# A change to a kernel

A Trainium2 kernel in Tile. Each change is traced through the code before it is run; then its result is given, and at the end why.

## The inputs

From the reference program:

~~~python
kernel_name = 'mk_sandwich_d1_jaxref_r8_cf1b76'
~~~

The reference program's inputs, by name, type and shape:

~~~text
L0_attn_x: float32 [16, 256, 256]
L0_attn_W_Q: float32 [16, 256, 128]
L0_attn_W_K: float32 [16, 256, 128]
L0_attn_W_V: float32 [16, 256, 128]
L0_attn_W_O: float32 [16, 128, 256]
L0_attn_b_Q: float32 [16, 128]
L0_attn_b_K: float32 [16, 128]
L0_attn_b_V: float32 [16, 128]
L0_attn_b_O: float32 [256]
L0_ffn_gate_W_packed: int32 [2048, 128]
L0_ffn_gate_scales: float32 [2048, 8]
L0_ffn_up_W_packed: int32 [2048, 128]
L0_ffn_up_scales: float32 [2048, 8]
L0_ffn_down_W_packed: int32 [256, 1024]
L0_ffn_down_scales: float32 [256, 64]
~~~

## The kernel

This version passes the check below. Parts that the changes do not touch are left out, as marked.

~~~python
import math
from collections import deque
from contextlib import ExitStack
import concourse.bass as bass
import concourse.tile as tile
from concourse import mybir
from concourse._compat import with_exitstack
from concourse.masks import make_identity
# ... lines 9 to 14 stand in the diff
P = 128
NT = B * S
TB = 512
NBLK = NT // TB
NG = 8
BIG = 1.0e30
EPS = 1e-5
@with_exitstack
def kernel_body(
    ctx: ExitStack,
    tc: tile.TileContext,
    x: bass.AP,
    wq: bass.AP,
    wk: bass.AP,
    wv: bass.AP,
    wo: bass.AP,
    bq: bass.AP,
# ... lines 32 to 41 left out
):
    nc = tc.nc
    qscale = -1.0 / math.sqrt(E)
    const = ctx.enter_context(tc.tile_pool(name="const", bufs=1))
    wp = ctx.enter_context(tc.tile_pool(name="w", bufs=2))
    work = ctx.enter_context(tc.tile_pool(name="work", bufs=2))
    small = ctx.enter_context(tc.tile_pool(name="small", bufs=3))
    dram = ctx.enter_context(tc.tile_pool(name="dram", bufs=1, space=bass.MemoryType.DRAM))
    ps = ctx.enter_context(tc.tile_pool(name="ps", bufs=1, space=bass.MemoryType.PSUM))
    def f(ap):
        return ap.bitcast(F32)
    ident = const.tile([P, P], F32, name="ident")
    make_identity(nc, ident)
# ... lines 55 to 57 left out
        out=mask[:, P:], in_=mask[:, P:], pattern=[[-1, P]],
        compare_op=ALU.is_ge, fill=BIG, base=0, channel_multiplier=1,
    )
    mhalf = const.tile([P, 4], F32, name="mhalf")
    nc.gpsimd.memset(mhalf, -0.5)
    bqk = const.tile([P, 3, H], F32, name="bqk")
    bqs = const.tile([P, H], F32, name="bqs")
    boT = const.tile([P, 2], F32, name="boT")
    x1d = dram.tile([NT, D], F32, name="x1d")
    XT = {}
    ready = set()
    queue = [None]
    def dma(dst, src):
        if queue[0] is None:
            queue[0] = nc.sync.dma_start(dst, src).ins
            return
# ... lines 74 to 87 stand in the diff
            ins = op(dst, *args, **kw)
        last[ins.ins.engine] = ins.ins
# ... lines 90 to 110 stand in the diff
        return False
    def add(jobs, job):
        jobs.append([job, 0])
    def overdue(time):
# ... lines 115 to 127 stand in the diff
                if jobs is not splits:
                    for e in range(2):
                        credit[e] -= spent[e] - before[e]
    def finish(jobs):
        while jobs:
            step(jobs, True)
            overdue(now[0] + 2)
    def await_(found, key, jobs):
        while key not in found:
            step(jobs, True)
    def half(t, b, hf):
        r = b * TB + hf * S
        return t[r : r + S, :].rearrange("(t p) d -> p t d", p=P)
    def ln_stats(srcs):
        n = len(srcs)
        st = small.tile([P, 4, 6], F32, tag="st", name="st")
        mv = small.tile([P, 4, 2], F32, tag="mv", name="mv")
        rs = small.tile([P, 4], F32, tag="rs", name="rs")
        for t in range(n):
            run(nc.vector.bn_stats, st[:, t, :], srcs[t])
            if t % 2:
                yield
        for t in range(n):
            run(nc.vector.bn_aggr, mv[:, t, :], st[:, t, :])
        run(nc.vector.tensor_scalar, rs[:, :n], mv[:, :n, 1], EPS, None, ALU.add)
        run(nc.gpsimd.tensor_tensor, rs[:, :n], rs[:, :n], mhalf[:, :n], ALU.pow)
        yield
        return mv, rs
    def pairs_of_h(ap, out):
        return ap.rearrange("p (two h) -> p two h" if out else "p (h two) -> p two h", two=2)
    def ln_apply(dst, src, mv, rs, t):
        spent[1] += D
# ... lines 160 to 169 stand in the diff
        return xs
    def wide(name):
        return work.tile([P, 4, D], F32, tag="wide", name=name, bufs=4)
    def spread(hop, tr):
        to = hop.rearrange("(k j) a n -> a j k n", k=4)
        for a in range(4):
            dma(to[a], tr[32 * a : 32 * (a + 1)])
    def turn_tokens(hop, xn):
        tr = wide("xtr").rearrange("p a b -> p (a b)").rearrange("p (k m i) -> p k m i", k=4, m=8)
        for kt in range(2):
            run(
                nc.vector.transpose,
                tr[:, :, 4 * kt : 4 * kt + 4, :].rearrange("p k t i -> p t k i"),
                xn[:, :, kt * P : (kt + 1) * P].rearrange("p t (k j) -> p t k j", k=4),
            )
            yield 1 + kt
        spread(hop, tr.rearrange("p k m i -> p k (m i)"))
        yield -3
    def split_tokens(key, hop):
        xr = wide("xr")
        dma(xr, hop)
        yield -5
        xr = xr.rearrange("p a (m i) -> p m a i", m=8)
        xt = work.tile([P, 2, 2, TB], F32R, tag="xT", name="xT", bufs=4)
        for kt in range(2):
            src = xr[:, 4 * kt : 4 * kt + 4]
            hi, lo = (xt[:, h, kt, :].rearrange("p (t a i) -> p t a i", t=4, a=4) for h in range(2))
            run(nc.scalar.copy, hi, src)
            run(nc.gpsimd.tensor_tensor, lo, src, f(hi), ALU.subtract)
            yield
        XT[key] = xt
        ready.add(key)
    def ln1(b):
        xs = [x_load(x, b, hf) for hf in range(2)]
        yield -4
        mv, rs = yield from ln_stats([xs[hf][:, t, :] for hf in range(2) for t in range(2)])
        xn = wide("xn")
        for t in range(4):
            ln_apply(xn[:, t, :], xs[t // 2][:, t % 2, :], mv, rs, t)
            yield
# ... lines 210 to 245 stand in the diff
    def w_raw(g, n):
        src = {"q": wq, "k": wk, "v": wv, "o": wo}[n]
        raw = work.tile([P, 512], F32, tag="raw", name=f"raw{n}", bufs=6)
        dma(raw, src[g])
        RAW[g, n] = raw
    def w_tile(n):
        return wp.tile([P, 2, 1024 if n == "v" else 512], F32R, tag=f"w{n}", name=f"w{n}", bufs=2)
    def w_view(w):
        return w.rearrange("p s (k c) -> p s k c", k=2)
    HALF = {}
    def w_split(p, n):
        raw = RAW.pop((p, n)).rearrange("p (k c) -> p k c", k=2)
        key, done = p, True
        if n == "v":
            key, done = p // 2, p % 2
            w = HALF.pop(key) if done else w_tile(n)
            if not done:
                HALF[key] = w
            wv_ = w_view(w)[:, :, :, (p % 2) * 256 : (p % 2 + 1) * 256]
        else:
            w = w_tile(n)
            wv_ = w_view(w)
        c = qscale if n == "q" else 1.0
        run(nc.scalar.activation, wv_[:, 0], raw, AF.Copy, scale=c)
        if n in "vo":
            run(nc.gpsimd.tensor_tensor, wv_[:, 1], raw, f(wv_[:, 0]), ALU.subtract)
        else:
            run(nc.vector.scalar_tensor_tensor, wv_[:, 1], raw, c, f(wv_[:, 0]), ALU.mult, ALU.subtract)
        ahead = p + (2 if n == "v" else 1)
        if ahead < NG:
            w_raw(ahead, n)
        if done:
            W[key, n] = w_view(w)
            late.append((now[0] + 2, w_keep, (key, n, w)))
# ... lines 280 to 282 left out
    def split(p, n):
        w_split(p, n)
        yield
# ... lines 286 to 301 left out
    MOVING_LAST = ((0, 0), (1, 0), (0, 1))
    STATIONARY_LAST = ((0, 0), (0, 1), (1, 0))
    def mm3(o, terms, passes=STATIONARY_LAST, start=True, stop=True, shared=False):
        todo = [(lhs(a), rhs(c)) for lhs, rhs in terms for a, c in passes]
        for i, (lhs, rhs) in enumerate(todo):
            run(
                nc.tensor.matmul, o, lhs, rhs, start=start and i == 0, stop=stop and i == len(todo) - 1, skip_group_check=shared
            )
    units = [(b, g, j) for b in range(NBLK) for g in range(NG) for j in range(2)]
    N = len(units)
    pairs = [(b, g) for b in range(NBLK) for g in range(NG)]
    Q, K, V, PR, TR, HOP, PT, PH, Z, PO = {}, {}, {}, {}, {}, {}, {}, {}, {}, {}
    def st_qk(i):
        b, g, j = units[i]
        h = 2 * g + j
        await_(ready, (1, b), urgent)
        await_(W, (i // 2, "k"), splits)
        await_(W, (i // 2, "q"), splits)
        xt = XT[1, b]
        wk_, wq_ = W[i // 2, "k"], W[i // 2, "q"]
        cols = slice(j * E, (j + 1) * E)
        pk = ps.tile([P, TB], F32, tag="pk", name="pk")
        mm3(pk, [(lambda a, kt=kt: wk_[:, a, kt, cols], lambda c, kt=kt: xt[:, c, kt, :]) for kt in range(2)], MOVING_LAST)
        kh = work.tile([P, TB], F32R, tag="kh", name="kh")
        kl = work.tile([P, TB], F32R, tag="kl", name="kl")
        kr = work.tile([P, 2, P], F32, tag="kr", name="kr")
        bias = bqk[:, 1, h : h + 1]
        run(nc.scalar.activation, kh, pk, AF.Identity, bias=bias)
        run(nc.scalar.activation, kr, pk.rearrange("p (a c) -> p a c", a=2)[:, :, 0:P], AF.Identity, bias=bias)
        run(nc.vector.scalar_tensor_tensor, kl, pk, bias, f(kh), ALU.add, ALU.subtract)
        K[i] = (kh, kl, kr)
        pq = ps.tile([P, TB], F32, tag="pq", name="pq")
        mm3(pq, [(lambda a, kt=kt: wq_[:, a, kt, cols], lambda c, kt=kt: xt[:, c, kt, :]) for kt in range(2)], MOVING_LAST)
        qh = work.tile([P, 2, P], F32R, tag="qh", name="qh")
        ql = work.tile([P, 2, P], F32R, tag="ql", name="ql")
        qr = work.tile([P, 2, P], F32, tag="qr", name="qr")
# ... lines 338 to 345 stand in the diff
        await_(W, (w, "v"), splits)
        xt, wt = XT[1, w // (NG // 2)], W[w, "v"]
        pv = ps.tile([P, 4 * E], F32, tag="pv", name="pv")
        tok = slice(bi * S + hf * P, bi * S + hf * P + P)
        mm3(pv, [(lambda a, kt=kt: xt[:, a, kt, tok], lambda c, kt=kt: wt[:, c, kt, :]) for kt in range(2)])
        if hf == 0:
            if bi == 0:
                V[w] = [
# ... lines 354 to 363 stand in the diff
        pr = work.tile([P, 3, 2, P], F32, tag="pr", name="pr")
        mn = small.tile([P, 2, 2], F32, tag="mn", name="mn")
        sm = small.tile([P, 2, 2], F32, tag="sm", name="sm")
        rc = small.tile([P, 2, 2], F32, tag="rc", name="rc")
        parts = ((0, slice(0, 1)), (1, slice(1, 3)))
        scb = []
        for bi in range(2):
            sc = ps.tile([P, 3 * P], F32, tag="sc", name="sc", bufs=2)
            ks = slice(bi * S, (bi + 1) * S)
            run(nc.tensor.matmul, sc[:, 0:P], qr[:, bi, :], kr[:, bi, :], start=True, stop=True)
            mm3(sc[:, P:], [(lambda a: (qh, ql)[a][:, bi, :], lambda c: (kh, kl)[c][:, ks])])
            for q, cs in ((0, slice(0, P)), (1, slice(P, 3 * P))):
                run(
                    nc.vector.tensor_tensor_reduce,
                    sc[:, cs], sc[:, cs], mask[:, 2 * P - (cs.stop - cs.start) :], scale=1.0, scalar=3.0e38,
                    op0=ALU.add, op1=ALU.min, accum_out=mn[:, bi, q : q + 1],
                )
# ... lines 381 to 395 stand in the diff
                    ALU.mult, ALU.mult,
                )
        PR[u] = pr
# ... lines 399 to 410 stand in the diff
        spread(HOP[u], TR.pop(u).rearrange("p k m i -> p k (m i)"))
    def st_b(u):
        pt = work.tile([P, 4, 6, 32], F32, tag="pt", name="pt")
        dma(pt.rearrange("p a m i -> p a (m i)"), HOP.pop(u))
        PT[u] = pt
    def st_p(u):
        pt = PT.pop(u).rearrange("p a m i -> p m a i")
        ph = work.tile([P, 2, 2, P], F32R, tag="ph", name="ph")
# ... lines 419 to 427 stand in the diff
        ph, pl, pd = PH.pop(u)
        vh, vl, vr = V[u // 4]
        e = slice(u % 4 * E, (u % 4 + 1) * E)
        pz = ps.tile([P, TB], F32, tag="pz", name="pz")
        for bi in range(2):
            o = pz[:, bi * S : (bi + 1) * S]
            mm3(o, [(lambda a: (vh, vl)[a][:, bi, e], lambda c: (ph, pl)[c][:, :, bi, :])], MOVING_LAST, stop=False)
            run(nc.tensor.matmul, o[:, P:], vr[:, bi, e], pd[:, bi, :], start=False, stop=True)
# ... lines 436 to 443 stand in the diff
        await_(W, (p, "o"), splits)
        w = W[p, "o"]
        z = [Z[2 * p + j] for j in range(2)]
        if g == 0:
            PO[b, dh] = ps.tile([P, TB], F32, tag=f"po{dh}", name="po")
        po = PO[b, dh]
        cols = slice(dh * P, (dh + 1) * P)
        mm3(
            po, [(lambda a, j=j: w[:, a, j, cols], lambda c, j=j: z[j][c]) for j in range(2)], MOVING_LAST,
            start=g == 0, stop=g == NG - 1, shared=True,
        )
# ... lines 455 to 461 stand in the diff
        return wide("oback").rearrange("p a b -> p (a b)").rearrange("p (a h t j) -> p a h t j", a=4, h=2, t=4)
    def back(tr, dh, src):
        return run(
            nc.vector.transpose, tr[:, :, dh].rearrange("p a t j -> p t a j"),
            src.rearrange("p (t a j) -> p t a j", t=4, a=4),
        )
    def back_load(tr):
        hop = dram.tile([P, 4, 2 * P], F32, tag="ohop", name="ohop", bufs=2)
        spread(hop, tr.rearrange("p a h t j -> p a (h t j)"))
        yield -3
        o = wide("o")
        dma(o, hop)
        yield -5
        o = o.rearrange("p k (h t j) -> p t h k j", h=2, t=4)
        return [o[:, t] for t in range(4)]
    def cols4(ap):
        return ap.rearrange("p (h k j) -> p h k j", h=2, k=4)
    HOP2 = {}
    def mid(b, oT):
        tr = back_tile()
        for dh in range(2):
            back(tr, dh, oT[:, dh])
            yield 1 + dh
        o = yield from back_load(tr)
        xs = [x_load(x, b, hf) for hf in range(2)]
        xt = [xs[t // 2][:, t % 2, :] for t in range(4)]
        mv, rs = yield from ln_stats(o)
        att = wide("att")
        for t in range(4):
            ln_apply(cols4(att[:, t, :]), o[t], mv, rs, t)
            yield
        for hf in range(2):
            run(nc.gpsimd.tensor_tensor, xs[hf], xs[hf], att[:, 2 * hf : 2 * hf + 2, :], ALU.add)
            yield
        mv, rs = yield from ln_stats(xt)
        for hf in range(2):
            dma(half(x1d, b, hf), xs[hf])
        xn = wide("xn")
        for t in range(4):
            ln_apply(pairs_of_h(xn[:, t, :], True), pairs_of_h(xt[t], False), mv, rs, t)
            yield
        HOP2[b] = dram.tile([P, 4, 2 * P], F32, name=f"xhop{b}")
        yield from turn_tokens(HOP2[b], xn)
        ready.add((0, b))
# ... lines 506 to 526 stand in the diff
        if then:
# ... lines 528 to 613 stand in the diff
        nb = ln_shift(mv, rs, 4)
        yield
        fa = wide("fa")
        for t in range(4):
# ... lines 618 to 624 stand in the diff
    def end_now(b, oT, tags):
        fa = wide("fa")
        for hf in range(2):
# ... lines 628 to 668 stand in the diff
        odd = i % 2 == 1
        if p >= 0 and not odd and p < len(pairs):
            b, g = pairs[p]
            if g == 0 and b + 1 < NBLK:
                add(urgent, ln1(b + 1))
            if b == 0 and g == 7:
                pieces = [(fg, n) for fg in range(NG) for n in "gud"]
# ... lines 676 to 683 stand in the diff
            st_o(p - 1, i % 2)
        slot()
        if i + 4 < N:
            st_qk(i + 4)
        if 0 <= i + 3 < N:
            st_t(i + 3)
        if 0 <= i < N:
            st_z(i)
        if i + 4 < N:
            st_v(i + 4)
        if 0 <= i + 2 < N:
            st_b(i + 2)
        if 0 <= i + 3 < N:
            st_w(i + 3)
        for pn, n in ((p + 1, "o"), (p + 5, "v")) if odd else ((p + 3, "k"), (p + 3, "q")):
            if pn > {"o": -1, "v": 2}.get(n, 0):
                w_get(pn, n)
# ... lines 701 to 735 stand in the diff
    import numpy as np
    import concourse.bacc as bacc
    from concourse.bass_utils import run_bass_kernel_spmd
    a = {n.removeprefix("L0_"): np.asarray(v) for n, v in inputs.items()}
    def heads(w):
        return w.reshape(NG, 2, 2, P, E).transpose(0, 3, 2, 1, 4).reshape(NG, P, 512)
    def rows(w):
        return w.reshape(NG, P, 2, P).transpose(0, 3, 2, 1).reshape(NG, P, 256)
    def row_scales(s):
        return s.reshape(NG, P, 2, 8).transpose(0, 3, 2, 1).reshape(NG, 8, 256)
    laid = {
        "x": a["attn_x"].reshape(NT, D),
        "wq": heads(a["attn_W_Q"]),
        "wk": heads(a["attn_W_K"]),
        "wv": heads(a["attn_W_V"]),
        "wo": a["attn_W_O"].reshape(NG, 2, E, D).transpose(0, 2, 1, 3).reshape(NG, P, 512),
# ... lines 752 to 763 left out
    arrays, args = {}, []
# ... lines 765 to 768 left out
    for i, (shape, dtype) in enumerate(_OUTS):
# ... lines 770 to 775 left out
~~~

## The check

Each version is built for the chip and then run in the instruction-level simulator with its race detector on. The run must end, and the outputs must be finite and agree with the reference within bounds. A version can fail by a data race, a semaphore race, a deadlock, NaN or inf, wrong values, a read of memory that it has not written, or a refusal by the build. The simulator fills memory that was never written with NaN and refuses most reads of bytes that still belong to an earlier tile. Tile gives a tile its slot at its first write; tiles of one tag take their slots in the order in which the code first writes them, while other ready work may be reordered; a deadlock over slots is found when the kernel is built.

## Change 1, to the kernel above

~~~diff
--- before.py
+++ after.py
@@ -9,6 +9,7 @@
 F32 = mybir.dt.float32
 F32R = mybir.dt.float32r
 I32 = mybir.dt.int32
+BF16 = mybir.dt.bfloat16
 AF = mybir.ActivationFunctionType
 ALU = mybir.AluOpType
 B, S, D, H, E, FF = 16, 256, 256, 16, 128, 2048
@@ -74,14 +75,13 @@
         with tc.issue_after(queue[0]):
             queue[0] = nc.sync.dma_start(dst, src).ins
     last = {}
-    strict = [False]
     spent = [0, 0]
     def run(op, dst, *args, **kw):
         if op.__self__ in (nc.vector, nc.gpsimd):
             cols = max(math.prod(ap.shape[1:]) for ap in (dst, args[0]))
+            if op == nc.vector.tensor_scalar:
+                cols //= 2
             spent[op.__self__ is nc.gpsimd] += 100 + cols
-        if not strict[0]:
-            return op(dst, *args, **kw)
         with ExitStack() as behind:
             for m in last.values():
                 behind.enter_context(tc.issue_after(m))
@@ -90,21 +90,14 @@
         return ins
     urgent, behind, splits, idle = deque(), deque(), deque(), deque()
     now = [0]
-    marks = {}
     late = deque()
-    def front(ins):
-        marks[ins.ins.engine] = ins.ins
     def step(jobs, force=False):
         while jobs and (force or jobs[0][1] <= now[0]):
-            with ExitStack() as after:
-                if not strict[0]:
-                    for m in marks.values():
-                        after.enter_context(tc.issue_after(m))
-                try:
-                    wait = next(jobs[0][0]) or 1
-                except StopIteration:
-                    jobs.popleft()
-                    continue
+            try:
+                wait = next(jobs[0][0]) or 1
+            except StopIteration:
+                jobs.popleft()
+                continue
             jobs[0][1] = now[0] + abs(wait)
             if wait > 0:
                 return True
@@ -115,13 +108,13 @@
         while late and late[0][0] <= time:
             _, do, args = late.popleft()
             do(*args)
-    share = [480, 480]
+    share = [480, 560]
     credit = [0, 0]
     def slot():
         now[0] += 1
         overdue(now[0])
         for e in range(2):
-            credit[e] = min(credit[e] + share[e], 2 * share[e])
+            credit[e] = min(credit[e] + share[e], 4 * share[e])
         for jobs in (urgent, splits, behind, idle):
             before = list(spent)
             if (jobs is splits or min(credit) > 0) and step(jobs):
@@ -160,10 +153,10 @@
         run(nc.gpsimd.tensor_scalar, dst, src, mv[:, t, 0:1], rs[:, t : t + 1], ALU.subtract, ALU.mult)
     def ln_shift(mv, rs, n):
         nb = small.tile([P, 4], F32, tag="nb", name="nb")
-        nc.vector.scalar_tensor_tensor(nb[:, :n], mv[:, :n, 0], -1.0, rs[:, :n], ALU.mult, ALU.mult)
+        run(nc.vector.scalar_tensor_tensor, nb[:, :n], mv[:, :n, 0], -1.0, rs[:, :n], ALU.mult, ALU.mult)
         return nb
     def ln_apply_act(dst, src, nb, rs, t):
-        nc.scalar.activation(dst, src, AF.Identity, bias=nb[:, t : t + 1], scale=rs[:, t : t + 1])
+        run(nc.scalar.activation, dst, src, AF.Identity, bias=nb[:, t : t + 1], scale=rs[:, t : t + 1])
     def x_load(src, b, hf):
         xs = work.tile([P, 2, D], F32, tag="xs", name="xs", bufs=4)
         dma(xs, half(src, b, hf))
@@ -210,36 +203,38 @@
         hop = dram.tile([P, 4, 2 * P], F32, tag="xhop", name="xhop", bufs=2)
         yield from turn_tokens(hop, xn)
         yield from split_tokens((1, b), hop)
-    def to_xT(b, hf, xn, tag):
-        tp = ps.tile([P, 2, S], F32, tag=tag, name="tpx")
-        for kt in range(2):
-            for t in range(2):
-                nc.tensor.transpose(
-                    tp[:, kt, t * P : (t + 1) * P], xn[:, t, kt * P : (kt + 1) * P], ident
-                )
-        if hf == 0:
-            XT[1, b] = work.tile([P, 2, 2, TB], F32R, tag="xT", name="xT", bufs=4)
-        cols = slice(hf * S, (hf + 1) * S)
-        hi, lo = XT[1, b][:, 0, :, cols], XT[1, b][:, 1, :, cols]
-        nc.scalar.copy(hi, tp)
-        return nc.vector.tensor_tensor(lo, tp, f(hi), ALU.subtract)
-    def ln1_now(b):
-        xs = [x_load(x, b, hf) for hf in range(2)]
-        yield
-        mvrs = [None, None]
+    def first_tokens():
+        xs = [x_load(x, 0, hf) for hf in range(2)]
+        yield
+        stats = []
         for hf in range(2):
-            mvrs[hf] = yield from ln_stats([xs[hf][:, t, :] for t in range(2)])
+            stats.append((yield from ln_stats([xs[hf][:, t, :] for t in range(2)])))
+        w_split(0, "k")
         xn = wide("xn")
+        nb = ln_shift(*stats[1], 2)
+        for t in range(2):
+            mv, rs = stats[0]
+            run(
+                nc.vector.tensor_scalar,
+                xn[:, t, :], xs[0][:, t, :], mv[:, t, 0:1], rs[:, t : t + 1], ALU.subtract, ALU.mult,
+            )
+        for t in range(2):
+            ln_apply_act(xn[:, 2 + t, :], xs[1][:, t, :], nb, stats[1][1], t)
+        w_split(0, "q")
+        xt = XT[1, 0] = work.tile([P, 2, 2, TB], F32R, tag="xT", name="xT", bufs=4)
         for hf in range(2):
-            for t in range(2):
-                mv, rs = mvrs[hf]
-                nc.vector.tensor_scalar(
-                    xn[:, 2 * hf + t, :], xs[hf][:, t, :], mv[:, t, 0:1], rs[:, t : t + 1], ALU.subtract, ALU.mult
-                )
-        w_split(0, "k")
-        for hf in range(2):
-            front(to_xT(b, hf, xn[:, 2 * hf : 2 * hf + 2, :], ("pk", "pq")[hf]))
-        ready.add((1, b))
+            tp = ps.tile([P, 2, S], F32, tag=("pk", "pq")[hf], name="tpx")
+            for kt in range(2):
+                for t in range(2):
+                    run(
+                        nc.tensor.transpose,
+                        tp[:, kt, t * P : (t + 1) * P], xn[:, 2 * hf + t, kt * P : (kt + 1) * P], ident,
+                    )
+            cols = slice(hf * S, (hf + 1) * S)
+            hi, lo = xt[:, 0, :, cols], xt[:, 1, :, cols]
+            run(nc.scalar.copy, hi, tp)
+            run(nc.vector.tensor_tensor, lo, tp, f(hi), ALU.subtract)
+        ready.add((1, 0))
     W = {}
     RAW = {}
     WD = {}
@@ -338,8 +333,8 @@
         bias = bqs[:, h : h + 1]
         pq2 = pq.rearrange("p (a c) -> p a c", a=2)
         run(nc.scalar.activation, qh, pq2[:, :, P:], AF.Identity, bias=bias)
-        front(run(nc.scalar.activation, qr, pq2[:, :, 0:P], AF.Identity, bias=bias))
-        front(run(nc.vector.scalar_tensor_tensor, ql, pq2[:, :, P:], bias, f(qh), ALU.add, ALU.subtract))
+        run(nc.scalar.activation, qr, pq2[:, :, 0:P], AF.Identity, bias=bias)
+        run(nc.vector.scalar_tensor_tensor, ql, pq2[:, :, P:], bias, f(qh), ALU.add, ALU.subtract)
         Q[i] = (qh, ql, qr)
     def st_v(k):
         w, (hf, bi) = k // 4, divmod(k % 4, 2)
@@ -354,10 +349,10 @@
                     work.tile([P, 2, 4 * E], t, tag=n, name=n) for t, n in ((F32R, "vh"), (F32R, "vl"), (F32, "vr"))
                 ]
             vh, vl, _ = V[w]
-            front(run(nc.scalar.copy, vh[:, bi], pv))
-            front(run(nc.vector.tensor_tensor, vl[:, bi], pv, f(vh[:, bi]), ALU.subtract))
+            run(nc.scalar.copy, vh[:, bi], pv)
+            run(nc.vector.tensor_tensor, vl[:, bi], pv, f(vh[:, bi]), ALU.subtract)
         else:
-            front(run(nc.scalar.copy, V[w][2][:, bi], pv))
+            run(nc.scalar.copy, V[w][2][:, bi], pv)
     def st_s(u):
         qh, ql, qr = Q.pop(u)
         kh, kl, kr = K.pop(u)
@@ -381,15 +376,13 @@
             scb.append(sc.rearrange("p (a c) -> p a c", a=3))
         for bi in range(2):
             for q, cs in parts:
-                front(
-                    run(
+                run(
                         nc.scalar.activation, pr[:, cs, bi, :], scb[bi][:, cs, :], AF.Exp,
                         bias=mn[:, bi, q : q + 1], scale=-1.0, accum_out=sm[:, bi, q : q + 1],
                     )
-                )
         slot()
         for bi in range(2):
-            front(run(nc.vector.reciprocal, rc[:, bi, :], sm[:, bi, :]))
+            run(nc.vector.reciprocal, rc[:, bi, :], sm[:, bi, :])
             for q, cs in parts:
                 run(
                     nc.gpsimd.tensor_scalar, pr[:, cs, bi, :], pr[:, cs, bi, :], rc[:, bi, q : q + 1], 1.0,
@@ -399,12 +392,10 @@
     def st_t(u):
         pr = PR.pop(u)
         tr = work.tile([P, 4, 6, 32], F32, tag="tr", name="tr")
-        front(
-            run(
+        run(
                 nc.vector.transpose,
                 tr.rearrange("p k m i -> p m k i"), pr.rearrange("p c b (k j) -> p (c b) k j", k=4)
             )
-        )
         TR[u] = tr
     def st_w(u):
         HOP[u] = dram.tile([P, 4, 6 * 32], F32, tag="hop", name="hop", bufs=4)
@@ -419,9 +410,9 @@
         pl = work.tile([P, 2, 2, P], F32R, tag="pl", name="pl")
         pd = work.tile([P, 2, P], F32, tag="pd", name="pd")
         four = [t.rearrange("p c b (a i) -> p (c b) a i", a=4) for t in (ph, pl)]
-        front(run(nc.scalar.copy, four[0], pt[:, 0:4]))
+        run(nc.scalar.copy, four[0], pt[:, 0:4])
         run(nc.gpsimd.tensor_tensor, four[1], pt[:, 0:4], f(four[0]), ALU.subtract)
-        front(run(nc.scalar.copy, pd.rearrange("p b (a i) -> p b a i", a=4), pt[:, 4:6]))
+        run(nc.scalar.copy, pd.rearrange("p b (a i) -> p b a i", a=4), pt[:, 4:6])
         PH[u] = (ph, pl, pd)
     def st_z(u):
         b, g, j = units[u]
@@ -436,8 +427,8 @@
         zh = work.tile([P, TB], F32R, tag="zh", name="zh", bufs=3)
         zl = work.tile([P, TB], F32R, tag="zl", name="zl", bufs=3)
         bias = bqk[:, 2, 2 * g + j : 2 * g + j + 1]
-        front(run(nc.scalar.activation, zh, pz, AF.Identity, bias=bias))
-        front(run(nc.vector.scalar_tensor_tensor, zl, pz, bias, f(zh), ALU.add, ALU.subtract))
+        run(nc.scalar.activation, zh, pz, AF.Identity, bias=bias)
+        run(nc.vector.scalar_tensor_tensor, zl, pz, bias, f(zh), ALU.add, ALU.subtract)
         Z[u] = (zh, zl)
     def st_o(p, dh):
         b, g = pairs[p]
@@ -455,7 +446,7 @@
         if g == NG - 1:
             if dh == 0:
                 PO[b] = wide("oT").rearrange("p a b -> p (a b)").rearrange("p (h n) -> p h n", h=2)
-            front(run(nc.scalar.activation, PO[b][:, dh], po, AF.Identity, bias=boT[:, dh : dh + 1]))
+            run(nc.scalar.activation, PO[b][:, dh], po, AF.Identity, bias=boT[:, dh : dh + 1])
             if dh == 1:
                 add(behind, mid(b, PO.pop(b)))
     def back_tile():
@@ -506,21 +497,20 @@
     FW = {}
     FD = {}
     FSRC = {"g": (gp, gs), "u": (up, us), "d": (dp, ds)}
-    def f_tile(n):
-        return wp.tile([P, 2, 2, 256], F32R, tag=f"f{n}", name=f"w{n}", bufs=2)
     LD = {}
-    def f_temp(dtype, name):
-        return work.tile([P, 2, 256], dtype, tag="raw", name=name, bufs=6)
     def f_load(g, n):
         psrc, ssrc = FSRC[n]
-        ld = f_temp(F32, "ld")
+        ld = work.tile([P, 2, 256], F32, tag="raw", name="ld", bufs=6)
         pk, sc = ld[:, 0, :].bitcast(I32), ld[:, 1, :]
         dma(pk, psrc[g])
         dma(sc, ssrc[g].unsqueeze(1).to_broadcast([8, 16, 256]))
         LD[g, n] = pk, sc
     def f_make(g, n, then):
         pk, sc = LD.pop((g, n))
-        c, sg, t, v = f_temp(I32, "codes"), f_temp(F32, "sg"), f_temp(F32, "t"), f_temp(F32, "v")
+        def small_tile(dtype, name):
+            return work.tile([P, 2, 256], dtype, tag="code", name=name, bufs=3)
+        c = work.tile([P, 2, 256], I32, tag="raw", name="codes", bufs=6)
+        sg, t, v = small_tile(BF16, "sg"), small_tile(BF16, "t"), small_tile(BF16, "v")
         run(nc.vector.tensor_scalar, c[:, 0, :], pk, 15, None, ALU.bitwise_and)
         run(nc.vector.tensor_scalar, c[:, 1, :], pk, 4, 15, ALU.arith_shift_right, ALU.bitwise_and)
         yield
@@ -528,86 +518,208 @@
             f_load(*then)
         run(nc.vector.tensor_scalar, sg, c, 8.0, -2.0, ALU.is_ge, ALU.mult)
         run(nc.vector.tensor_scalar, c, c, 7, None, ALU.bitwise_and)
-        yield
-        run(nc.vector.tensor_scalar, t, c, 4.0, 0.5, ALU.max, ALU.mult)
-        run(nc.vector.scalar_tensor_tensor, v, c, 0.5, t, ALU.mult, ALU.add)
-        yield
-        run(nc.vector.tensor_scalar, t, c, 6.0, 8.0, ALU.max, ALU.subtract)
-        run(nc.gpsimd.tensor_tensor, v, v, t, ALU.add)
+        run(nc.vector.tensor_scalar, t, c, 2.0, 8.0, ALU.mult, ALU.subtract)
+        yield
+        run(nc.vector.scalar_tensor_tensor, v, c, 0.5, t, ALU.mult, ALU.max)
+        run(nc.vector.scalar_tensor_tensor, v, c, 2.0, v, ALU.subtract, ALU.max)
         yield
         run(nc.vector.scalar_tensor_tensor, v, sg, 1.0, v, ALU.add, ALU.mult)
-        run(nc.gpsimd.tensor_tensor, v, v, sc.unsqueeze(1).to_broadcast([P, 2, 256]), ALU.mult)
-        yield
-        w = f_tile(n) if strict[0] else w_view(w_tile("kqo"["gud".index(n)]))
-        run(nc.scalar.copy, w[:, 0], v)
-        run(nc.gpsimd.tensor_tensor, w[:, 1], v, f(w[:, 0]), ALU.subtract)
+        scb = sc.unsqueeze(1).to_broadcast([P, 2, 256])
+        if n == "d":
+            full = work.tile([P, 2, 256], F32, tag="raw", name="full", bufs=6)
+            w = f_tile(n)
+            run(nc.gpsimd.tensor_tensor, full, v, scb, ALU.mult)
+            yield
+            run(nc.scalar.copy, w[:, 0], full)
+            run(nc.gpsimd.tensor_tensor, w[:, 1], full, f(w[:, 0]), ALU.subtract)
+        else:
+            full = work.tile([P, 8, P], F32, tag="eight", name="full", bufs=1)
+            run(nc.gpsimd.tensor_tensor, full[:, 0:4].rearrange("p (k c) n -> p k (c n)", k=2), v, scb, ALU.mult)
+            yield
+            a11, a21, a12, a22, s1, s2, s3, s4 = (full[:, m] for m in range(8))
+            for o, l, r, op in (
+                (s1, a21, a22, ALU.add), (s2, s1, a11, ALU.subtract), (s3, a11, a21, ALU.subtract),
+                (s4, a12, s2, ALU.subtract),
+            ):
+                run(nc.gpsimd.tensor_tensor, o, l, r, op)
+            yield
+            w = f_tile(n)
+            run(nc.scalar.copy, w[:, 0], full)
+            run(nc.gpsimd.tensor_tensor, w[:, 1, 0:4], full[:, 0:4], f(w[:, 0, 0:4]), ALU.subtract)
+            yield
+            run(nc.gpsimd.tensor_tensor, w[:, 1, 4:8], full[:, 4:8], f(w[:, 0, 4:8]), ALU.subtract)
         late.append((now[0] + 2, f_keep, (g, n, w)))
         yield
+    def f_tile(n):
+        if n == "d":
+            return wp.tile([P, 2, 2, 256], F32R, tag="fd", name="wd", bufs=2)
+        if n == "g":
+            return wp.tile([P, 2, 1024], F32R, tag="wv", name="wg", bufs=2).rearrange("p s (m c) -> p s m c", m=8)
+        return wp.tile([P, 2, 8, P], F32R, tag="fs", name="wu", bufs=2)
     def f_keep(g, n, w):
-        FD[g, n] = dram.tile([P, 2, 2, 256], F32, name=f"f{n}{g}")
+        FD[g, n] = dram.tile(list(w.shape), F32, name=f"f{n}{g}")
         dma(FD[g, n], f(w))
-    def f_get(sb, g, n):
-        if sb < NBLK // 2:
+    def f_get(k, n):
+        sb, g = divmod(k, NG)
+        if sb < NSB:
             while (g, n) not in FD:
                 step(idle, True)
                 overdue(now[0] + 2)
             w = f_tile(n)
             dma(f(w), FD[g, n])
-            FW[sb, g, n] = w
+            FW[k, n] = w
+    NSB = NBLK // 2
+    NGRP = NSB * NG
+    X = {}
     I = {}
-    def st_gu(q, c):
-        sb, g, bb = parts[q]
-        b = 2 * sb + bb
-        await_(ready, (2, b), urgent)
-        for n in "gu":
-            await_(FW, (sb, g, n), idle)
-        xt = XT[2, b]
-        wg, wu = FW[sb, g, "g"], FW[sb, g, "u"]
-        cols = slice(c * P, (c + 1) * P)
-        pg = ps.tile([P, TB], F32, tag=("pk", "pq")[c], name="pg")
-        mm3(pg, [(lambda a, kt=kt: wg[:, a, kt, cols], lambda s, kt=kt: xt[:, s, kt, :]) for kt in range(2)], MOVING_LAST)
-        pu = ps.tile([P, TB], F32, tag="sc", name="pu", bufs=2)
-        mm3(pu, [(lambda a, kt=kt: wu[:, a, kt, cols], lambda s, kt=kt: xt[:, s, kt, :]) for kt in range(2)], MOVING_LAST)
-        ge = work.tile([P, TB], F32, tag="kh", name="ge")
-        nc.scalar.activation(ge, pg, AF.Gelu_apprx_tanh)
-        it = work.tile([P, TB], F32, tag="kl", name="it")
-        nc.vector.tensor_tensor(it, pu, ge, ALU.mult)
-        th, tl, bufs = (("zh", "zl", 3), ("ph", "pl", 2))[c]
-        ih = work.tile([P, TB], F32R, tag=th, name="ih", bufs=bufs)
-        il = work.tile([P, TB], F32R, tag=tl, name="il", bufs=bufs)
-        front(nc.scalar.copy(ih, it))
-        front(nc.vector.tensor_tensor(il, it, f(ih), ALU.subtract))
-        I[q, c] = (ih, il)
+    def x_ops(sb):
+        xr = []
+        for b in (2 * sb, 2 * sb + 1):
+            xr.append(wide("xr"))
+            dma(xr[-1], HOP2[b])
+            yield -1
+        yield -5
+        def block(kt, bb):
+            return xr[bb].rearrange("p a (m i) -> p m a i", m=8)[:, 4 * kt : 4 * kt + 4]
+        def four(ap):
+            return ap.rearrange("p (t a i) -> p t a i", t=4, a=4)
+        ops = X[sb] = {}
+        full = {}
+        def two():
+            t = wide("xsum").rearrange("p a b -> p (a b)")
+            return t[:, :TB], t[:, TB:]
+        def put(name, hi, lo, src):
+            run(nc.scalar.copy, four(hi), src)
+            run(nc.gpsimd.tensor_tensor, four(lo), src, f(four(hi)), ALU.subtract)
+            ops[name] = hi, lo
+        def pair():
+            t = work.tile([P, 2, 2, TB], F32R, tag="xT", name="xT", bufs=4)
+            return [(t[:, 0, k], t[:, 1, k]) for k in range(2)]
+        p1, p2 = pair()
+        put("11", *p1, block(0, 0))
+        yield
+        put("21", *p2, block(1, 0))
+        yield
+        t1, t2 = two()
+        run(nc.gpsimd.tensor_tensor, four(t1), block(0, 1), block(0, 0), ALU.subtract)
+        yield
+        run(nc.gpsimd.tensor_tensor, four(t2), block(1, 1), four(t1), ALU.subtract)
+        yield
+        p1, p2 = pair()
+        put("t2", *p1, four(t2))
+        yield
+        put("t1", *p2, four(t1))
+        yield
+        t3, t4 = two()
+        run(nc.gpsimd.tensor_tensor, four(t3), block(1, 1), block(0, 1), ALU.subtract)
+        yield
+        run(nc.gpsimd.tensor_tensor, four(t4), four(t2), block(1, 0), ALU.subtract)
+        yield
+        w = w_tile("k")
+        put("t3", w[:, 0], w[:, 1], four(t3))
+        yield
+        w = w_tile("q")
+        put("22", w[:, 0], w[:, 1], block(1, 1))
+        yield
+        hi = work.tile([P, TB], F32R, tag="ph", name="xh")
+        lo = work.tile([P, TB], F32R, tag="pl", name="xl")
+        put("t4", hi, lo, four(t4))
+        yield
+    def sb_tile(tag, name, bufs):
+        return work.tile([P, TB], F32, tag=tag, name=name, bufs=bufs)
+    class Two:
+        def __init__(self, k, n):
+            self.k, self.n = k, n
+            self.w = FW[k, n]
+            self.tag = "pk" if n == "g" else "pq"
+        def product(self, bank, slot_, op, start):
+            sb = self.k // NG
+            while sb not in X or op not in X[sb]:
+                step(idle if idle and sb else behind, True)
+                overdue(now[0] + 2)
+            hl = X[sb][op]
+            mm3(bank, [(lambda a: self.w[:, a, slot_], lambda c: hl[c])], MOVING_LAST, start=start, shared=True)
+        def copy(self, bank, tag, bufs=2):
+            t = sb_tile(tag, "part", bufs)
+            run(nc.scalar.copy, t, bank)
+            return t
+        def done(self, c, bb, a, op, b, engine=None):
+            t = sb_tile("raw", "sum", 6)
+            run((engine or nc.vector).tensor_tensor, t, a, b, op)
+            if self.n == "g":
+                run(nc.scalar.activation, t, t, AF.Gelu_apprx_tanh)
+                GE[self.k, c, bb] = t
+            else:
+                run(nc.vector.tensor_tensor, t, t, GE.pop((self.k, c, bb)), ALU.mult)
+                tag, pool = (("vh", work), ("vl", work), ("vr", work), ("wo", wp))[2 * bb + c]
+                i = pool.tile([P, 2, TB], F32R, tag=tag, name="inter", bufs=2)
+                run(nc.scalar.copy, i[:, 0], t)
+                run(nc.vector.tensor_tensor, i[:, 1], t, f(i[:, 0]), ALU.subtract)
+                I[self.k, c, bb] = i
+        def m1(self):
+            self.a = ps.tile([P, TB], F32, tag=self.tag, name="pa")
+            self.product(self.a, 0, "11", True)
+            self.m1_ = self.copy(self.a, "kh")
+        def m2(self):
+            d = ps.tile([P, TB], F32, tag="sc", name="pd2", bufs=2)
+            self.product(d, 2, "21", True)
+            self.done(0, 0, d, ALU.add, self.m1_)
+        def m6(self):
+            self.product(self.a, 5, "t2", False)
+            self.u2 = self.copy(self.a, "kl")
+        def m5(self):
+            self.f = ps.tile([P, TB], F32, tag="sc", name="pf", bufs=2)
+            self.product(self.f, 4, "t1", True)
+            self.m5_ = self.copy(self.f, "zh", 3)
+        def m7(self):
+            self.product(self.a, 6, "t3", False)
+            self.u3 = self.copy(self.a, "zl", 3)
+            self.done(1, 1, self.u3, ALU.add, self.m5_, nc.gpsimd)
+        def m3(self):
+            self.product(self.f, 7, "22", False)
+            self.done(0, 1, self.f, ALU.add, self.u2)
+        def m4(self):
+            e = ps.tile([P, TB], F32, tag=self.tag, name="pe")
+            self.product(e, 3, "t4", True)
+            self.done(1, 0, self.u3, ALU.subtract, e)
+    GE = {}
+    GRP = {}
+    def part(k, name):
+        if k < NGRP:
+            for n in "gu":
+                if (k, n) not in GRP:
+                    GRP[k, n] = Two(k, n)
+                getattr(GRP[k, n], name)()
     ACC = {}
     X1 = {}
-    def st_d(q, halves, cs=(0, 1)):
-        sb, g, bb = parts[q]
+    def st_d(k, bb, dh):
+        if not 0 <= k < NGRP:
+            return
+        sb, g = divmod(k, NG)
         b = 2 * sb + bb
-        await_(FW, (sb, g, "d"), idle)
-        w = FW[sb, g, "d"]
+        w = FW[k, "d"]
         tags = (("po0", "po1"), ("pv", "pz"))[bb]
-        for dh in halves:
-            if g == 0 and 0 in cs:
-                ACC[b, dh] = ps.tile([P, TB], F32, tag=tags[dh], name="pd")
-            po = ACC[b, dh]
-            cols = slice(dh * P, (dh + 1) * P)
-            mm3(
-                po, [(lambda a, k=k: w[:, a, k, cols], lambda s, k=k: I[q, k][s]) for k in cs], MOVING_LAST,
-                start=g == 0 and 0 in cs, stop=g == NG - 1 and 1 in cs, shared=True,
-            )
-            if g == NG - 1 and 1 in cs:
-                if sb < NBLK // 2 - 1:
-                    if dh == 0:
-                        ACC[b] = back_tile()
-                    front(back(ACC[b], dh, po))
-                    if dh == 1:
-                        add(urgent, end(b, ACC.pop(b)))
-                else:
-                    if dh == 0:
-                        ACC[b] = wide("oT").rearrange("p a b -> p (a b)").rearrange("p (h n) -> p h n", h=2)
-                    front(nc.scalar.copy(ACC[b][:, dh], po))
-                    if dh == 1:
-                        add(urgent, end_now(b, ACC.pop(b), tags))
+        if g == 0:
+            ACC[b, dh] = ps.tile([P, TB], F32, tag=tags[dh], name="pd")
+        po = ACC[b, dh]
+        cols = slice(dh * P, (dh + 1) * P)
+        mm3(
+            po, [(lambda a, c=c: w[:, a, c, cols], lambda s, c=c: I[k, c, bb][:, s]) for c in range(2)], MOVING_LAST,
+            start=g == 0, stop=g == NG - 1, shared=True,
+        )
+        if g == NG - 1:
+            if sb < NSB - 1:
+                if dh == 0:
+                    ACC[b] = back_tile()
+                back(ACC[b], dh, po)
+                if dh == 1:
+                    add(urgent, end(b, ACC.pop(b)))
+            else:
+                if dh == 0:
+                    ACC[b] = wide("oT").rearrange("p a b -> p (a b)").rearrange("p (h n) -> p h n", h=2)
+                run(nc.scalar.copy, ACC[b][:, dh], po)
+                if dh == 1:
+                    add(urgent, end_now(b, ACC.pop(b), tags))
     def end(b, tr):
         o = yield from back_load(tr)
         mv, rs = yield from ln_stats(o)
@@ -618,7 +730,7 @@
             ln_apply_act(cols4(fa[:, t, :]), o[t], nb, rs, t)
             yield
         for hf in range(2):
-            nc.gpsimd.tensor_tensor(X1[b][hf], X1[b][hf], fa[:, 2 * hf : 2 * hf + 2, :], ALU.add)
+            run(nc.gpsimd.tensor_tensor, X1[b][hf], X1[b][hf], fa[:, 2 * hf : 2 * hf + 2, :], ALU.add)
             yield
         for hf in range(2):
             dma(half(out, b, hf), X1[b][hf])
@@ -628,41 +740,35 @@
             tp = ps.tile([P, 2, D], F32, tag=tags[hf], name="tpo")
             for t in range(2):
                 for dh in range(2):
-                    nc.tensor.transpose(
-                        tp[:, t, dh * P : (dh + 1) * P], oT[:, dh, (2 * hf + t) * P : (2 * hf + t + 1) * P], ident
+                    run(
+                        nc.tensor.transpose,
+                        tp[:, t, dh * P : (dh + 1) * P], oT[:, dh, (2 * hf + t) * P : (2 * hf + t + 1) * P], ident,
                     )
             mv, rs = yield from ln_stats([tp[:, t, :] for t in range(2)])
             nb = ln_shift(mv, rs, 2)
             for t in range(2):
                 ln_apply_act(fa[:, 2 * hf + t, :], tp[:, t, :], nb, rs, t)
-            (nc.vector if b == NBLK - 1 else nc.gpsimd).tensor_tensor(
-                X1[b][hf], X1[b][hf], fa[:, 2 * hf : 2 * hf + 2, :], ALU.add
-            )
+            run(nc.vector.tensor_tensor, X1[b][hf], X1[b][hf], fa[:, 2 * hf : 2 * hf + 2, :], ALU.add)
             dma(half(out, b, hf), X1[b][hf])
             yield
-    def scale_bias():
-        nc.gpsimd.tensor_scalar(bqs, bqk[:, 0, :], qscale, 1.0, ALU.mult, ALU.mult)
-        yield
-    first = ln1_now(0)
+    first = first_tokens()
     next(first)
-    for n in "kqvo":
+    for n in "kqv":
         w_raw(0, n)
     dma(bqk[:, 0, :], bq)
     dma(bqk[:, 1, :], bk)
     dma(bqk[:, 2, :], bv)
     dma(boT, bo)
     w_raw(1, "v")
+    w_raw(0, "o")
     warm = ps.tile([P, 4, P], F32, tag="pz", name="warm")
     for n in range(24):
-        nc.tensor.transpose(warm[:, n % 4, :], ident, ident)
+        run(nc.tensor.transpose, warm[:, n % 4, :], ident, ident)
     add(urgent, first)
     finish(urgent)
-    add(urgent, scale_bias())
-    for p, n in ((0, "q"), (0, "v"), (1, "v")):
-        add(splits, split(p, n))
-    finish(urgent)
-    finish(splits)
-    strict[0] = True
+    run(nc.gpsimd.tensor_scalar, bqs, bqk[:, 0, :], qscale, 1.0, ALU.mult, ALU.mult)
+    for p in range(2):
+        w_split(p, "v")
     w_get(2, "v")
     for i in range(-4, N + 2):
         p = i // 2
@@ -676,8 +782,8 @@
                 f_load(*pieces[0])
                 for m, piece in enumerate(pieces):
                     add(idle, f_make(*piece, pieces[m + 1] if m + 1 < len(pieces) else None))
-            if b == NBLK - 1 and 4 <= g < 6:
-                add(urgent, split_tokens((2, g - 4), HOP2[g - 4]))
+            if b == NBLK - 1 and g == 2:
+                add(behind, x_ops(0))
         if 0 <= i + 3 < N:
             st_s(i + 3)
         if 0 <= p - 1 < len(pairs):
@@ -701,35 +807,42 @@
         if 0 <= i + 1 < N:
             st_p(i + 1)
         slot()
-        if i == N - 4:
+        if i == N - 5:
             for n in "gud":
-                f_get(0, 0, n)
-    parts = [(sb, g, bb) for sb in range(NBLK // 2) for g in range(NG) for bb in range(2)]
-    strict[0], share[:] = False, (4000, 4000)
-    for q in range(len(parts) + 1):
-        stages = []
-        if q < len(parts):
-            sb, g, bb = parts[q]
-            if g == 3 and sb + 1 < NBLK // 2:
-                b = 2 * sb + 2 + bb
-                await_(ready, (0, b), behind)
-                add(urgent, split_tokens((2, b), HOP2[b]))
-            if g == NG - 2:
-                b = 2 * sb + bb
-                X1[b] = [x_load(x1d, b, hf) for hf in range(2)]
-            stages.extend((st_gu, (q, c)) for c in range(2))
-        if 0 < q < len(parts):
-            stages.extend((st_d, (q - 1, (hf,))) for hf in range(2))
-            stages = [stages[n] for n in (0, 2, 1, 3)]
-        elif q > 0:
-            stages.extend((st_d, (q - 1, (0, 1), (c,))) for c in range(2))
-        for st, args in stages:
-            st(*args)
-            for _ in range(2 if q < 2 or q >= len(parts) - 2 else 1):
-                slot()
-        if q < len(parts) and bb == 0:
+                f_get(0, n)
+        if i >= N - 3:
+            for name in (("m1",), ("m2",), ("m6",), (), ())[i - (N - 3)]:
+                part(0, name)
+    share[:] = 500, 800
+    for k in range(NGRP + 1):
+        sb, g = divmod(k, NG)
+        if k < NGRP:
+            if g == 3 and sb + 1 < NSB:
+                while not {(0, 2 * sb + 2), (0, 2 * sb + 3)} <= ready:
+                    step(behind, True)
+                add(idle, x_ops(sb + 1))
+            if g == NG - 3:
+                for b in (2 * sb, 2 * sb + 1):
+                    X1[b] = [x_load(x1d, b, hf) for hf in range(2)]
+        if k > 0:
+            for name in ("m1", "m2", "m6"):
+                part(k, name)
+        st_d(k - 1, 1, 0)
+        slot()
+        part(k, "m5")
+        slot()
+        part(k, "m7")
+        st_d(k - 1, 1, 1)
+        slot()
+        part(k, "m3")
+        st_d(k - 1, 0, 0)
+        slot()
+        part(k, "m4")
+        st_d(k - 1, 0, 1)
+        if k < NGRP:
             for n in "gud":
-                f_get(*((sb, g + 1) if g + 1 < NG else (sb + 1, 0)), n)
+                f_get(k + 1, n)
+        slot()
     finish(urgent)
 _OUTS = [((NT, D), "float32")]
 def kernel(**inputs):
~~~

### Trace

1. The hunks, in order.
 - Header and `run`: adds `BF16`; `strict`, `front` and `marks` go, and every `run` is now chained per engine through `issue_after`.
 - `share`, `credit`: pacing of the background jobs changes.
 - `ln_shift`, `ln_apply_act`: moved onto `run`.
 - `first_tokens` replaces `ln1_now` and `to_xT` (banks pk and pq, tag xT).
 - Attention stages: only the `front(...)` wrappers go.
 - `f_make`: new tags "code" and "eight"; eight weight blocks; "g" tiles move to tag "wv", "u" to "fs".
 - `x_ops`, `Two`, `part`: a seven-product 2x2 scheme; tags wide, xT, wk, wq, ph, pl, raw, kh, kl, zh, zl, vh, vl, vr, wo; banks pk, pq and sc.
 - `st_d`, `end_now`, startup, main loop: `x_ops(0)` joins `behind` at g == 2 of the last block; parts m1, m2 and m6 of group 0 run at i = N-3 to N-1; a new FFN loop follows.

2. Is the algebra right? "p (k c) n" puts W[k,c] at slot 2k+c, so slots 0 to 3 are A11, A21, A12 and A22. `s1=a21+a22`, `s2=s1-a11`, `s3=a11-a21`, `s4=a12-s2`. On the x side, t1=B12-B11, t2=B22-t1, t3=B22-B12, t4=t2-B21. Then C11=m1+m2, C12=m1+m6+m5+m3, C22=m1+m6+m7+m5, C21=m1+m6+m7-m4. The four `done` calls match these.

3. Code values: t=2c-8, then max(0.5c, t), then max(c-2, v). For c = 0 to 7 this gives 0, .5, 1, 1.5, 2, 3, 4, 6, all exact in BF16, so the narrow tiles lose nothing.

4. PSUM accumulation: `m6` uses start False on the bank m1 opened. The bank holds one [P,512] fp32 tile of 2 KiB. The Trainium skill's PSUM page says a matmul without the first flag adds where bits are set, and only TensorE changes them. The ACT copy between leaves them set. Each `done` has at most one PSUM input, and the GpSimd call takes `u3` and `m5_`, both in SBUF.

5. Banks: pk, pq, pv, pz, po0, po1 and two sc make eight. `m1` at i=125 follows the last `st_qk` (i=123) and last `st_s` (i=124). In the FFN, pf for g and u fills both sc slots, after both d tiles have been read.

6. Space, in KiB. The w pool: wk 8, wq 8, wo 8, wv 16, fd 8, fs 16 = 64. The work pool: wide 16, raw 12, xT 32, k tiles 10, q tiles 6, v tiles 24, pr/tr/pt 18, ph/pl 8, pd 2, zh/zl 12, xs 8, code 3, eight 4 = 155. That is 224256 bytes. Const is about 1856 and small about 864, giving 226976 against 229376 active. The 16 KiB scratch cannot be fully reserved, since the earlier version's sum of about 215 KiB would not have fitted either. The growth is 7 KiB; the exact limit is not printed.

7. Tag "wv", bufs=2: the "g" tile of `f_make` now competes with attention's v tiles. At i=3, `st_v(7)` is the last use of w=1, and `w_get(6,"v")` comes next in code. If later blocks load at even pairs, both slots are always live and the "g" tile has no room. The body of `w_get` is left out, so this stays a serious suspicion only.

8. Tag "wide", bufs=4, is decided by printed lines. `x_ops` takes two `xr`, then `xsum` for t1/t2, then a second `xsum` for t3/t4. When t3 is first written, which of the earlier three may be released? xr0 is still read by t4 (`block(1, 0)`). xr1 is still read by t3 itself and by "22". The first `xsum` is still read by t4 through `four(t2)`. All three are live, so the second `xsum` needs the fourth slot.

9. Who else takes that slot? `PO[b] = wide("oT")` at g == 7, dh == 0. For block 7 that is pair 63: p-1=63, i=128. It stays live until `mid(7)` reads it, and `mid(7)` is appended to `behind` after `x_ops(0)`. `step` advances only `jobs[0]`, so every mid(7) instruction follows all of x_ops(0) in code.

10. Does `x_ops(0)` reach t3 before i=128? `mid(6)` is added at i=113 (pair 55, dh=1) and stands ahead of it. Its least waits are: 1+2+3+5 for the transposes and hop, 3 for stats, 4 for apply, 2 for adds, 3, 4, then 1+2+3: 33 slots. There are at most three slots per i (one in `st_s`, two in the loop), and two remain at i=113. So mid(6) ends at about i=124 at best; credit can only delay it.

11. From there `x_ops` loads xr0 and xr1 around i=124 and reaches `yield -5` at i=125. `m1` at the end of i=125 forces "11". At i=126 the two slots (no `st_s` any more) give "21" and t1. At i=127 they give t2 and the put of "t2", which m6 needs. i=128 then starts with `st_o(63, 0)`, which writes oT before any slot. The put of "t1" and then t3 come afterwards. A slower pace does not help: forcing stops at "t2" by the end of i=127.

12. So the first-write order is xr0, xr1, xsum1, oT, xsum2. The GpSimd write of t3 waits for a slot. The three x tiles are released only by operations behind t3 on the same ordered GpSimd chain. oT is released only by mid(7). Its `back_tile()` is itself a later "wide" tile, whose first write comes after xsum2's. No holder can let go: a cycle.

13. Could `m7` or another forced step let mid(7) overtake? `product` forces `behind` from its head, which is x_ops(0), and `idle` is chosen only for sb > 0. No line reorders the queue.

14. Other places: `X[1]` beside `X[0]` takes four xT, two wk, two wq and two ph/pl slots, which fit. `ACC` tiles are released by `back` before the next superblock. `first_tokens` writes xn, nb and xT before reading them, and `bqs` is written before the loop.

15. Ranking: the wide-slot cycle follows on every pace allowed by the printed waits; the wv pressure could produce the same kind of stop earlier. Neither gives wrong numbers first. The forecast is that the build finds a deadlock over slots, with a tight space sum as the lesser alternative.

Verdict before the run: it deadlocks (chance of passing: 20 in 100).

### Result

The version deadlocked.

~~~text
DeadlockException: Deadlock detected!
Tile wg_2259 (needed by I-2260, InstTensorCopy from kernel.py::88) is waiting for a slot of tag 'wv' of pool 'w' (bufs=2); all of that tag's slots are held by wv_1813, wv_2251.
If the tiles on a line above must be live at the same time, raise bufs= for their tag or give some of them another tag.
  line 885, in kernel: with tile.TileContext(nc) as tc:
~~~

## Trying a fix

Step 7 suspected this: wg_2259, for the copy I-2260, finds both `wv` slots held by wv_1813 and wv_2251. Building "g" in `fs` frees it. `t3, t4`, steps 8 to 12, and the overlapping `x_ops`, `end`, `mid` and `f_make` jobs need the same care.

~~~diff
--- before.py
+++ after.py
@@ -544,5 +544,5 @@
                 run(nc.gpsimd.tensor_tensor, o, l, r, op)
             yield
-            w = f_tile(n)
+            w = f_tile("u")
             run(nc.scalar.copy, w[:, 0], full)
             run(nc.gpsimd.tensor_tensor, w[:, 1, 0:4], full[:, 0:4], f(w[:, 0, 0:4]), ALU.subtract)
@@ -611,5 +611,5 @@
         put("t1", *p2, four(t1))
         yield
-        t3, t4 = two()
+        t3, t4 = t1, t2
         run(nc.gpsimd.tensor_tensor, four(t3), block(1, 1), block(0, 1), ALU.subtract)
         yield
@@ -809,4 +809,5 @@
         slot()
         if i == N - 5:
+            finish(idle)
             for n in "gud":
                 f_get(0, n)
@@ -819,6 +820,6 @@
         if k < NGRP:
             if g == 3 and sb + 1 < NSB:
-                while not {(0, 2 * sb + 2), (0, 2 * sb + 3)} <= ready:
-                    step(behind, True)
+                finish(urgent)
+                finish(behind)
                 add(idle, x_ops(sb + 1))
             if g == NG - 3:
~~~

Built "g" blocks leave `fs` through `f_keep`, and `f_get` fills `wv` only after the last `st_v`. Reusing t1 and t2 after their puts keeps `x_ops` at three wide tiles, so oT fits. Finishing `idle` at N-5, and `urgent` and `behind` at g == 3, frees `fd`, `wide` and the four `xs` slots before their next holders. No tile grows. Left-out job code, the tight space sum and another slot cycle remain as risks. Chance of passing: 62 in 100.

The patched version deadlocked.

~~~text
DeadlockException: Deadlock detected!
Tile xs_18795 (needed by I-18796, InstDMACopy from kernel.py::76) is waiting for a slot of tag 'xs' (without tag= or offset=, a tile's tag is its name) of pool 'work' (bufs=4); all of that tag's slots are held by xs_17661, xs_17663, xs_18791, xs_18793.
If the tiles on a line above must be live at the same time, raise bufs= for their tag or give some of them another tag.
  line 886, in kernel: with tile.TileContext(nc) as tc:
~~~

### A second try, on top of the first

The `wv` stop is gone; the patch fell short at another tag. The message's line names the copy I-18796 for xs_18795, held up by xs_17661, xs_17663, xs_18791 and xs_18793. Only `X1` loads four `xs` in a row, b first, so the older pair is likely X1[4] from k = 21 and the new ones belong to k = 29. `end(4)` and `end(5)` join `urgent` at k = 24, and `end` waits 18 slots, `end(5)` first. Five slots per k bring `end(5)`, not `end(4)`, to its stores by k = 29. The new load stands before those stores in the `dma` chain, so neither moves. The added `finish(urgent)` sits under `sb + 1 < NSB`, false for the last sb. The change's `g == NG - 3` loads set this off, so they must follow the unfinished `end` jobs in every sb.

~~~diff
--- before.py
+++ after.py
@@ -824,4 +824,5 @@
                 add(idle, x_ops(sb + 1))
             if g == NG - 3:
+                finish(urgent)
                 for b in (2 * sb, 2 * sb + 1):
                     X1[b] = [x_load(x1d, b, hf) for hf in range(2)]
~~~

At k = 29 both `end` jobs now write their stores before the four loads, so each `xs` slot is freed by work ahead of it in the `dma` chain. At k = 5, 13 and 21 the call finds `urgent` already empty. No tile or size is added, and `end_now` needs at most four wide tiles. Remaining risks are the space total, a race or values not yet checked, and the left-out lines. Chance of passing: 77 in 100.

The patched version passed the check.

The run confirms that both slot stops are gone; it was not run on a chip. The patch cures them for the check and gives up interleaving wherever `finish` drains a queue. "frees `fd`, `wide` and the four `xs` slots before their next holders" was false for `xs` at k = 29. No run tested the `t3, t4` reuse, `finish(idle)` or `finish(behind)` alone, so their need is unproven.

## Why change 1 failed

The rule, from the check's text: a tile takes its slot at its first write, so when every slot of its tag is held, the last use of at least one holder must be able to run before that write. The body of `w_get` is left out, so which attention blocks the two holders serve is inferred. Likely, `run` also keeps `st_v`'s ScalarE copies behind the waiting one, so the held weights stay unread.

Before the change `f_make` took `f_tile(n)`, with a tag of its own per name, while `strict[0]` held in the attention loop, and `w_tile("kqo"["gud".index(n)])` after it; "wv" served attention alone. Building in "fs" fits because both shapes are [P, 2, 8, 128]; `f_get` loads "g" into "wv" at i = 123, after `st_v(127)`.

The second fault follows the same rule through the ordered DMA chain: a load may not wait for a slot that a store behind it frees. Before, counting q from the start of a superblock, its two `end` jobs were queued by q = 16, and the next `X1` load came at q = 28, about 48 slots later at four or more per q; two `end` jobs need 36. The change leaves 23 slots from the queueing of `end(5)` in k = 24 to the load at k = 29. The same count holds from k = 8 to k = 13 and from k = 16 to k = 21, where the first patch's `finish(urgent)` at g == 3 had already drained the jobs.

On a chip. The build stops while the instructions are being ordered, so no program exists and nothing reaches a chip.

The trace in hindsight. The forecast of a deadlock over slots was right, but its deciding step 12 rested on a wide-slot cycle that neither message reports. Step 7 named the first cause, "the "g" tile of `f_make` now competes with attention's v tiles", and left it a suspicion because the body of `w_get` is left out; step 15 then put the wide cycle first. That cycle was never tested alone, and the patched version lacks its second `xsum`. Step 14 looked at other places but did not count `xs`, where the second stop showed. The space doubt of step 6 eases: the patched version builds with no tile's size changed.

To carry over. When a background job's tile is moved to a tag that the foreground loop prefetches, count the live tiles of that tag at the job's earliest and latest first write. With engine order forced by `issue_after`, a full tag can block the very operations that would free it. Count the last round of a loop too, where a guard written for the next round does not run.
